# A change to a kernel

A Trainium2 kernel in Tile for eight cores. Each change is traced through the code before it is run; then its result is given, and at the end why.

## The reference

~~~python
import numpy as np
import jax
import jax.numpy as jnp
def _softmax(x, axis=-1):
    return jax.nn.softmax(x, axis=axis)
def _gelu(x):
    return jax.nn.gelu(x, approximate=True)
def _silu(x):
    return jax.nn.silu(x)
def _sigmoid(x):
    return jax.nn.sigmoid(x)
def _layernorm(x, axis=-1, eps=1e-05):
    m = jnp.mean(x, axis=axis, keepdims=True)
    v = jnp.var(x, axis=axis, keepdims=True)
    return (x - m) / jnp.sqrt(v + eps)
def _scatter_add(tgt, idx, src, axis=0):
    return tgt.at[idx].add(src)
def _segment_sum(src, seg, n):
    return jax.ops.segment_sum(src, seg, n)
kernel_name = 'mk_seq_preln_d1_jaxref_r4_77cb8c'
def setup_float32(seed: int=0):
    np.random.seed(seed)
    _w = jnp.asarray
    def _L0_attn_setup():
        import jax, jax.numpy as jnp
        import numpy as np
        BLOCK = 64
        EPS = 1e-06
        def _silu(x):
            return x * jax.nn.sigmoid(x)
        key = jax.random.key(0)
        k1, k2, k3, k4 = jax.random.split(key, 4)
        embed_dim, hidden_dim = (512, 512)
        b, n, h = (2, 1024, 16)
        x = jax.random.normal(k1, (b, n, embed_dim), dtype=jnp.float32)
        slope_rate = jax.random.uniform(k2, (h, 1, 1), dtype=jnp.float32, minval=0.01, maxval=1.0)
        W_qkvu = jax.random.normal(k3, (4 * hidden_dim, embed_dim), dtype=jnp.float32) / np.sqrt(embed_dim)
        W_out = jax.random.normal(k4, (embed_dim, hidden_dim), dtype=jnp.float32) / np.sqrt(hidden_dim)
        return {'x': x, 'slope_rate': slope_rate, 'W_qkvu': W_qkvu, 'W_out': W_out}
    _L0_attn_in = _L0_attn_setup()
    def _L0_ffn_setup():
        import jax, jax.numpy as jnp
        import numpy as np
        HIDDEN = 512
        INTER = 1408
        B, S = (2, 512)
        def _ternary(key, shape):
            return jax.random.randint(key, shape, -1, 2).astype(jnp.float32)
        key = jax.random.key(0)
        ks = jax.random.split(key, 7)
        x = jax.random.normal(ks[0], (B, S, HIDDEN), dtype=jnp.float32)
        gate_w = _ternary(ks[1], (INTER, HIDDEN))
        up_w = _ternary(ks[2], (INTER, HIDDEN))
        down_w = _ternary(ks[3], (HIDDEN, INTER))
        gate_s = jax.random.uniform(ks[4], (INTER,), minval=0.01, maxval=0.1, dtype=jnp.float32)
        up_s = jax.random.uniform(ks[5], (INTER,), minval=0.01, maxval=0.1, dtype=jnp.float32)
        down_s = jax.random.uniform(ks[6], (HIDDEN,), minval=0.01, maxval=0.1, dtype=jnp.float32)
        return {'x': x, 'gate_w': gate_w, 'up_w': up_w, 'down_w': down_w, 'gate_s': gate_s, 'up_s': up_s, 'down_s': down_s}
    _L0_ffn_in = _L0_ffn_setup()
    _d = {'L0_attn_x': _L0_attn_in['x'], 'L0_attn_slope_rate': _L0_attn_in['slope_rate'], 'L0_attn_W_qkvu': _L0_attn_in['W_qkvu'], 'L0_attn_W_out': _L0_attn_in['W_out'], 'L0_ffn_gate_w': _L0_ffn_in['gate_w'], 'L0_ffn_up_w': _L0_ffn_in['up_w'], 'L0_ffn_down_w': _L0_ffn_in['down_w'], 'L0_ffn_gate_s': _L0_ffn_in['gate_s'], 'L0_ffn_up_s': _L0_ffn_in['up_s'], 'L0_ffn_down_s': _L0_ffn_in['down_s']}
    _x0 = _d['L0_attn_x']
    _d['L0_attn_x'] = jax.random.normal(jax.random.fold_in(jax.random.key(0), 1), (4, 1024, 512), dtype=_x0.dtype)
    del _x0
    return _d
def reference_float32(L0_attn_x, L0_attn_slope_rate, L0_attn_W_qkvu, L0_attn_W_out, L0_ffn_gate_w, L0_ffn_up_w, L0_ffn_down_w, L0_ffn_gate_s, L0_ffn_up_s, L0_ffn_down_s):
    def _L0_attn_ref(x, slope_rate, W_qkvu, W_out):
        import jax, jax.numpy as jnp
        import numpy as np
        BLOCK = 64
        EPS = 1e-06
        def _silu(x):
            return x * jax.nn.sigmoid(x)
        b, n, embed_dim = x.shape
        h = slope_rate.shape[0]
        hidden_dim = W_qkvu.shape[0] // 4
        d = hidden_dim // h
        NB = n // BLOCK
        qkvu = x @ W_qkvu.T
        q, k, v, u = jnp.split(qkvu, 4, axis=-1)
        def to_heads(t):
            return t.reshape(b, n, h, d).transpose(0, 2, 1, 3)
        q = _silu(to_heads(q))
        k = _silu(to_heads(k))
        v = to_heads(v)
        s = slope_rate
        arr = jnp.arange(1, BLOCK + 1, dtype=x.dtype)
        q_decay = jnp.exp(-s * arr[:, None])
        k_decay = jnp.exp(-s * (BLOCK - arr[:, None]))
        idx = arr[:, None] - arr[None, :]
        diag_decay = jnp.exp(jnp.where(idx >= 0, -s * idx, -jnp.inf))
        block_decay = jnp.exp(-s * BLOCK)
        def blk(t):
            return t.reshape(b, h, NB, BLOCK, d).transpose(2, 0, 1, 3, 4)
        qb, kb, vb = (blk(q), blk(k), blk(v))
        def step(kv, inp):
            qi, ki, vi = inp
            qkv_none_diag = jnp.einsum('bhmd,bhde->bhme', qi * q_decay, kv)
            qk = jnp.einsum('bhmd,bhsd->bhms', qi, ki) * diag_decay
            qkv_diag = jnp.einsum('bhms,bhse->bhme', qk, vi)
            kv_new = block_decay * kv + jnp.einsum('bhsd,bhse->bhde', ki * k_decay, vi)
            return (kv_new, qkv_none_diag + qkv_diag)
        kv0 = jnp.zeros((b, h, d, d), dtype=jnp.float32)
        _, outs = jax.lax.scan(step, kv0, (qb, kb, vb))
        o = outs.transpose(1, 2, 0, 3, 4).reshape(b, h, n, d)
        o = o.transpose(0, 2, 1, 3).reshape(b, n, hidden_dim)
        o = o * jax.lax.rsqrt(jnp.mean(o * o, axis=-1, keepdims=True) + EPS)
        o = u * o
        return o @ W_out.T
    def _L0_ffn_ref(x, gate_w, up_w, down_w, gate_s, up_s, down_s):
        import jax, jax.numpy as jnp
        import numpy as np
        HIDDEN = 512
        INTER = 1408
        B, S = (2, 512)
        def _ternary(key, shape):
            return jax.random.randint(key, shape, -1, 2).astype(jnp.float32)
        b, s, h = x.shape
        xf = x.reshape(b * s, h)
        g = jnp.einsum('th,ih->ti', xf, gate_w) * gate_s
        u = jnp.einsum('th,ih->ti', xf, up_w) * up_s
        hdn = jax.nn.silu(g) * u
        out = jnp.einsum('ti,hi->th', hdn, down_w) * down_s
        return out.reshape(b, s, -1)
    x = L0_attn_x
    x = x + _L0_attn_ref(_layernorm(x, axis=-1), L0_attn_slope_rate, L0_attn_W_qkvu, L0_attn_W_out)
    x = x + _L0_ffn_ref(_layernorm(x, axis=-1), L0_ffn_gate_w, L0_ffn_up_w, L0_ffn_down_w, L0_ffn_gate_s, L0_ffn_up_s, L0_ffn_down_s)
    return x
_drawn_inputs = setup_float32
def setup_float32(seed=0):
    import zlib
    import numpy as np
    out = dict(_drawn_inputs(seed))
    spreads = {}
    factors = {}
    for name, (base, spread) in spreads.items():
        noise = np.random.default_rng([zlib.crc32(name.encode()), seed]).standard_normal(out[name].shape)
        drawn = base * np.exp(spread * noise) if base else spread * noise
        out[name] = jnp.asarray(drawn.astype(out[name].dtype))
    for name, factor in factors.items():
        out[name] = (out[name] * factor).astype(out[name].dtype)
    return out
def setup_inputs():
    return {k: jnp.asarray(v).astype(jnp.bfloat16) for k, v in setup_float32(0).items()}
def reference(**inputs):
    out = reference_float32(**{k: v.astype(jnp.float32) for k, v in inputs.items()})
    return jax.tree.map(lambda v: v.astype(jnp.bfloat16), out)
~~~

## The kernel

This version passes the check below.

~~~python
from contextlib import ExitStack
from concourse import bass, mybir
from concourse.libnrt import PhysicalAddress, logical_to_physical_core_id
from concourse.replica_groups import get_dma_mask_from_physical
BF = mybir.dt.bfloat16
F32 = mybir.dt.float32
ALU = mybir.AluOpType
ACT = mybir.ActivationFunctionType
POOL = mybir.EngineType.Pool
SP = mybir.EngineType.SP
ALL8 = ("core_a", "core_b", "hbm")
ARMS = 256
ENGINES = {mybir.EngineType.PE, mybir.EngineType.Activation, mybir.EngineType.DVE, POOL, SP}
def input_shard_spec():
    return {
        "L0_attn_x": (("core_a", "core_b"), "hbm", None),
        "L0_attn_W_out": (ALL8, None),
        "L0_ffn_gate_w": (None, ("core_b", "hbm")),
        "L0_ffn_up_w": (None, ("core_b", "hbm")),
        "L0_ffn_down_w": (ALL8, None),
        "L0_ffn_down_s": (ALL8,),
    }
def peer_of(arm, rank):
    logical = arm.logical - arm.logical % 8 + rank
    phys = logical_to_physical_core_id(logical, arm.node_id_4)
    return PhysicalAddress.from_phys(phys, arm.node_id_4)
def kernel(tc, ins, outs):
    nc = tc.nc
    out = outs[0]
    x_in = ins["L0_attn_x"]
    slope = ins["L0_attn_slope_rate"]
    wqkvu = ins["L0_attn_W_qkvu"]
    wout = ins["L0_attn_W_out"]
    gw, uw, dw = ins["L0_ffn_gate_w"], ins["L0_ffn_up_w"], ins["L0_ffn_down_w"]
    gs, us, ds_ = ins["L0_ffn_gate_s"], ins["L0_ffn_up_s"], ins["L0_ffn_down_s"]
    with ExitStack() as es:
        cp = es.enter_context(tc.sbuf_pool(name="const", bufs=1))
        wp = es.enter_context(tc.sbuf_pool(name="work", bufs=4))
        pp = es.enter_context(tc.psum_pool(name="pp", bufs=3))
        sp = es.enter_context(tc.psum_pool(name="sp", bufs=4))
        ap = es.enter_context(tc.psum_pool(name="ap", bufs=1))
        def ct(shape, dt, name, tag=None):
            return cp.tile(shape, dt, name=name, tag=tag or name)
        def ps(dt=F32, pool=pp):
            nm = {id(pp): "ps", id(sp): "sc", id(ap): "pa"}[id(pool)]
            return pool.tile([128, 512 if dt == F32 else 1024], dt, name=nm, tag=nm)
        ev1 = ct([128, 8, 512], BF, "ev1")
        ev2 = ct([128, 8, 1664], BF, "ev2")
        ev3 = ct([128, 8, 704], BF, "ev3")
        mine1 = ct([128, 512], BF, "mine1")
        mine2 = ct([128, 1664], BF, "mine2")
        mine3 = ct([128, 704], BF, "mine3")
        sin = ct([128, 128], BF, "sin")
        pieces = [(0, 0, 512), (1, 0, 512), (2, 0, 512), (3, 0, 256), (3, 256, 256)]
        gath = [ct([128, 8, n], BF, f"gath{i}") for i, (_, _, n) in enumerate(pieces)]
        nc.gpsimd.memset(sin[:], 0.0)
        cc = es.enter_context(
            tc.collective(
                replica_groups=[list(range(8))],
                shared_outs=[ev1[:], ev2[:], ev3[:], sin[:]] + [g[:] for g in gath],
                sems=4 + len(pieces),
            )
        )
        s_w1, s_w2, s_w3, s_st, *s_g = cc.sems
        es.enter_context(tc.manual_schedule(engines=ENGINES))
        groups = "R p f -> S p R f"
        nhalf = ct([128, 1], F32, "nhalf")
        nc.vector.memset(nhalf[:], -0.5)
        ones = ct([128, 1], BF, "ones")
        nc.vector.memset(ones[:], 1.0)
        warm = ct([128, 1], F32, "warm")
        nc.scalar.activation(warm[:], nhalf[:], ACT.Exp)
        slb = ct([128, 16], BF, "slb")
        nc.scalar.dma_start(
            slb[:], slope[:, :, :].rearrange("h a b -> (h a b)").partition_broadcast(128)
        )
        xs = ct([128, 4, 512], BF, "xs")
        xv = x_in[0].rearrange("(t p) f -> p t f", p=128)
        wk_n = ct([128, 4, 512], BF, "wk_n")
        wq_n = ct([128, 4, 512], BF, "wq_n")
        qview = wqkvu[0:512, :].rearrange("(m p) f -> p m f", p=128)
        kview = wqkvu[512:1024, :].rearrange("(m p) f -> p m f", p=128)
        for t0, t1 in ((0, 1), (1, 2), (2, 4)):
            nc.sync.dma_start(xs[:, t0:t1, :], xv[:, t0:t1, :])
        for h in range(2):
            nc.scalar.dma_start(wk_n[:, 2 * h : 2 * h + 2, :], kview[:, 2 * h : 2 * h + 2, :])
        vu = ct([128, 512], BF, "vu")
        gu_n = ct([128, 11, 128], BF, "gu_n")
        wo_n = ct([64, 512], BF, "wo_n")
        dw_n = ct([64, 1408], BF, "dw_n")
        gus = ct([22, 128], BF, "gus")
        dsc = ct([64, 1], BF, "dsc")
        for arm in tc.SwitchCoreId([SP], n=ARMS):
            r = arm.logical % 8
            nc.sync.dma_start(vu[:], wqkvu[1024 + r * 128 : 1152 + r * 128, :])
            nc.sync.dma_start(wq_n[:], qview)
            nc.sync.dma_start(gu_n[:], (gw if r < 4 else uw)[:, :].rearrange("(j p) f -> p j f", p=128))
        nc.sync.dma_start(wo_n[:], wout[:, :])
        nc.sync.dma_start(dsc[:], ds_[:].unsqueeze(1))
        nc.sync.dma_start(dw_n[:], dw[:, :])
        nc.sync.dma_start(gus[0:11, :], gs[:].rearrange("(j p) -> j p", p=128))
        nc.sync.dma_start(gus[11:22, :], us[:].rearrange("(j p) -> j p", p=128))
        ident = ct([128, 128], BF, "ident")
        nc.gpsimd.memset(ident[:], 0.0)
        nc.gpsimd.affine_select(
            out=ident[:], in_=ident[:], compare_op=ALU.not_equal, fill=1.0,
            base=0, pattern=[[-1, 128]], channel_multiplier=1,
        )
        idx = ct([128, 128], F32, "idx")
        nc.gpsimd.iota(idx[:], pattern=[[1, 128]], base=0, channel_multiplier=-1,
                       allow_small_or_imprecise_dtypes=True)
        nc.gpsimd.tensor_scalar_max(idx[:], idx[:], 0.0)
        mp1 = ct([128, 128], F32, "mp1")
        nc.gpsimd.iota(mp1[:], pattern=[[1, 128]], base=1, channel_multiplier=0,
                       allow_small_or_imprecise_dtypes=True)
        rem = ct([128, 1], F32, "rem")
        nc.gpsimd.iota(rem[:], pattern=[[1, 1]], base=127, channel_multiplier=-1,
                       allow_small_or_imprecise_dtypes=True)
        coff = ct([128, 4], F32, "coff")
        nc.gpsimd.iota(coff[:], pattern=[[128, 4]], base=0, channel_multiplier=0,
                       allow_small_or_imprecise_dtypes=True)
        arg = ct([128, 1552], F32, "arg")
        dec = ct([128, 16, 128], BF, "dec")
        qdec = ct([128, 4, 128], BF, "qdec")
        nsl = ct([128, 16], F32, "nsl")
        nsp = ct([128, 4], F32, "nsp")
        lamf = ct([128, 16], F32, "lamf")
        lam = lamf[:].rearrange("p (c g) -> p c g", c=4)
        kdec = ct([128, 16], F32, "kdec")
        mask = dec[:]
        nc.vector.tensor_scalar_mul(nsl[:], slb[:], -1.0)
        nslv = nsl[:].rearrange("p (g j) -> p j g", j=4)
        for h in range(8):
            nc.scalar.activation(mask[:, h, :], idx[:], ACT.Exp, scale=nsl[:, h : h + 1])
        def mask_arg(h0, h1):
            nc.gpsimd.tensor_tensor(
                arg[:, (h0 - 8) * 128 : (h1 - 8) * 128].rearrange("p (h m) -> p h m", m=128),
                idx[:].unsqueeze(1).to_broadcast([128, h1 - h0, 128]),
                nsl[:, h0:h1].unsqueeze(2).to_broadcast([128, h1 - h0, 128]), ALU.mult)
        def mask_exp(h0, h1):
            nc.scalar.activation(mask[:, h0:h1, :],
                                 arg[:, (h0 - 8) * 128 : (h1 - 8) * 128].rearrange("p (h m) -> p h m", m=128),
                                 ACT.Exp)
        def mask_tri(h0, h1):
            nc.gpsimd.affine_select(
                out=mask[:, h0:h1, :], in_=mask[:, h0:h1, :], compare_op=ALU.is_ge, fill=0.0,
                base=0, pattern=[[0, h1 - h0], [1, 128]], channel_multiplier=-1,
            )
        def decay_args():
            for j in range(4):
                nc.gpsimd.tensor_copy(nsp[32 * j : 32 * j + 32, :], nslv[32 * j : 32 * j + 32, j, :])
            nc.gpsimd.tensor_tensor(
                arg[:, 1024:1536].rearrange("p (g m) -> p g m", g=4),
                mp1[:].unsqueeze(1).to_broadcast([128, 4, 128]),
                nsp[:].unsqueeze(2).to_broadcast([128, 4, 128]), ALU.mult)
            nc.gpsimd.tensor_tensor(
                arg[:, 1536:1552].rearrange("p (c g) -> p c g", c=4),
                coff[:].unsqueeze(2).to_broadcast([128, 4, 4]),
                nsp[:].unsqueeze(1).to_broadcast([128, 4, 4]), ALU.mult)
        def decay_exps():
            nc.scalar.activation(qdec[:].rearrange("p g m -> p (g m)"), arg[:, 1024:1536], ACT.Exp)
            nc.scalar.activation(lamf[:], arg[:, 1536:1552], ACT.Exp)
            nc.scalar.activation(kdec[:], nsl[:], ACT.Exp, scale=rem[:])
        def evac(eng, dst, src):
            if eng == "v":
                nc.vector.tensor_copy(dst, src)
            else:
                nc.scalar.copy(dst, src)
        def transpose4(src, dst, eng, pool=None):
            p = ps(BF, pool or pp)
            for k in range(4):
                nc.tensor.transpose(
                    p[:, k * 128 : k * 128 + 128], src[:, k * 128 : k * 128 + 128], ident[:]
                )
            evac(eng, dst, p[:, 0:512].rearrange("p (k f) -> p k f", k=4))
        def ln_stats(src):
            st = wp.tile([128, 6], F32, name="st", tag="st")
            mv = wp.tile([128, 2], F32, name="mv", tag="mv")
            rs = wp.tile([128, 1], F32, name="rs", tag="rs")
            nc.vector.bn_stats(st[:], src)
            nc.vector.bn_aggr(mv[:], st[:])
            nc.gpsimd.tensor_scalar_add(rs[:], mv[:, 1:2], 1e-5)
            nc.gpsimd.tensor_tensor(rs[:], rs[:], nhalf[:], ALU.pow)
            return mv, rs
        def ln_apply(src, mv, rs):
            xn = wp.tile([128, 512], BF, name="xn", tag="xn")
            nc.vector.tensor_scalar(xn[:], src, mv[:, 0:1], rs[:], ALU.subtract, ALU.mult)
            return xn
        xT = ct([128, 4, 512], BF, "xT")
        wkT = ct([128, 4, 512], BF, "wkT")
        wqT = ct([128, 4, 512], BF, "wqT")
        msl = [slice(m * 128, m * 128 + 128) for m in range(4)]
        mask_arg(8, 12)
        s1 = [None] * 4
        s1[0] = ln_stats(xs[:, 0, :])
        s1[1] = ln_stats(xs[:, 1, :])
        xn0 = ln_apply(xs[:, 0, :], *s1[0])
        transpose4(wk_n[:, 0, :], wkT[:, :, msl[0]], "s", sp)
        transpose4(wk_n[:, 1, :], wkT[:, :, msl[1]], "s", sp)
        mask_exp(8, 12)
        transpose4(xn0, xT[:, :, msl[0]], "s")
        s1[2] = ln_stats(xs[:, 2, :])
        xn1 = ln_apply(xs[:, 1, :], *s1[1])
        transpose4(wk_n[:, 2, :], wkT[:, :, msl[2]], "s", sp)
        transpose4(wk_n[:, 3, :], wkT[:, :, msl[3]], "s", sp)
        s1[3] = ln_stats(xs[:, 3, :])
        transpose4(xn1, xT[:, :, msl[1]], "v")
        m1 = mine1[:].rearrange("p (k f) -> p k f", k=4)
        transpose4(vu, m1, "s")
        mask_arg(12, 16)
        decay_args()
        inc1 = cc.remote_dma_broadcast_einops(ev1[:], mine1[:], remote_sem=s_w1, repeat=groups)
        cc.wait_inc(s_w1, inc1, acquire=[ev1[:]])
        xn2 = ln_apply(xs[:, 2, :], *s1[2])
        transpose4(xn2, xT[:, :, msl[2]], "v")
        xn3 = ln_apply(xs[:, 3, :], *s1[3])
        for m in range(2):
            transpose4(wq_n[:, m, :], wqT[:, :, msl[m]], "v", sp)
        transpose4(xn3, xT[:, :, msl[3]], "v")
        mask_exp(12, 16)
        decay_exps()
        warm2 = ct([128, 1], F32, "warm2")
        nc.scalar.activation(warm2[:], nhalf[:], ACT.Silu)
        for m in range(2, 4):
            transpose4(wq_n[:, m, :], wqT[:, :, msl[m]], "v", sp)
        for h in range(0, 16, 4):
            mask_tri(h, h + 4)
        kT = ct([128, 4, 512], BF, "kT")
        qT = ct([128, 4, 512], BF, "qT")
        qd = ct([128, 4, 512], BF, "qd")
        uT = ct([128, 4, 512], BF, "uT", "wq_n")
        vN = ct([128, 4, 512], BF, "vN")
        kd = ct([128, 4, 512], BF, "kd")
        def proj(w, dst, g):
            p = ps()
            for k in range(4):
                nc.tensor.matmul(p[:], lhsT=w[:, k, msl[g]], rhs=xT[:, k, :],
                                 start=k == 0, stop=k == 3)
            nc.scalar.activation(dst[:, g, :], p[:], ACT.Silu)
        def qdecay(g):
            nc.gpsimd.tensor_tensor(
                qd[:, g, :].rearrange("p (c m) -> p c m", c=4),
                qT[:, g, :].rearrange("p (c m) -> p c m", c=4),
                qdec[:, g, :].unsqueeze(1).to_broadcast([128, 4, 128]), ALU.mult)
        gusT = ct([128, 22], F32, "gusT")
        dsf = ct([64, 1], F32, "dsf")
        dd = ct([64, 64], BF, "dd")
        def share2():
            p = ps()
            for k in range(4):
                nc.tensor.matmul(p[:, k * 64 : k * 64 + 64], lhsT=wo_n[:, msl[k]],
                                 rhs=ident[0:64, 0:64], start=True, stop=True)
            nc.scalar.copy(mine2[:, 1408:1664], p[:, 0:256])
            for j0, j1 in ((0, 6), (6, 11)):
                p = ps(BF)
                for j in range(j0, j1):
                    nc.tensor.transpose(p[:, (j - j0) * 128 : (j - j0) * 128 + 128],
                                        gu_n[:, j, :], ident[:])
                nc.scalar.copy(mine2[:, j0 * 128 : j1 * 128], p[:, 0 : (j1 - j0) * 128])
            inc2 = cc.remote_dma_broadcast_einops(ev2[:], mine2[:], remote_sem=s_w2, repeat=groups)
            cc.wait_inc(s_w2, inc2, acquire=[ev2[:]])
        def share3():
            p = ps(BF)
            nc.tensor.transpose(p[:, 0:22], gus[:], ident[0:22, 0:22])
            nc.scalar.copy(gusT[:], p[:, 0:22])
            for j0, j1 in ((0, 8), (8, 11)):
                p = ps()
                for j in range(j0, j1):
                    nc.tensor.matmul(p[:, (j - j0) * 64 : (j - j0) * 64 + 64],
                                     lhsT=dw_n[:, j * 128 : j * 128 + 128],
                                     rhs=dd[:], start=True, stop=True)
                nc.scalar.copy(mine3[:, j0 * 64 : j1 * 64], p[:, 0 : (j1 - j0) * 64])
        def send3():
            inc3 = cc.remote_dma_broadcast_einops(ev3[:], mine3[:], remote_sem=s_w3, repeat=groups)
            cc.wait_inc(s_w3, inc3, acquire=[ev3[:]])
        P = [None] * 16
        def scores(g):
            banks = [ps(pool=sp) for _ in range(4)]
            for c in range(4):
                for j in range(4):
                    sl_ = slice(32 * j, 32 * j + 32)
                    nc.tensor.matmul(banks[j][:, msl[c]], lhsT=kT[sl_, g, msl[c]],
                                     rhs=qT[sl_, g, msl[c]], start=True, stop=True)
            for j in range(4):
                pt = cp.tile([128, 4, 128], BF, name="P", tag=f"P{4 * g + j}")
                src = banks[j][:].rearrange("p (c m) -> p c m", c=4)
                if j % 2:
                    raw = wp.tile([128, 4, 128], BF, name="raw", tag="raw", bufs=2)
                    nc.scalar.copy(raw[:], src)
                    src = raw[:]
                nc.vector.tensor_tensor(
                    pt[:], src, mask[:, 4 * g + j, :].unsqueeze(1).to_broadcast([128, 4, 128]),
                    ALU.mult)
                P[4 * g + j] = pt
        def vproj(t):
            p = ps()
            for k in range(4):
                nc.tensor.matmul(p[:], lhsT=xT[:, k, msl[t]], rhs=ev1[:, 0:4, msl[k]],
                                 start=k == 0, stop=k == 3)
            nc.scalar.copy(vN[:, t, :], p[:])
        def kdecay(t):
            p = ps(BF)
            for g in range(4):
                nc.tensor.transpose(p[:, msl[g]], kT[:, g, msl[t]], ident[:])
            nc.vector.tensor_tensor(
                kd[:, t, :].rearrange("p (h d) -> p h d", h=16),
                p[:, 0:512].rearrange("p (h d) -> p h d", h=16),
                kdec[:].unsqueeze(2).to_broadcast([128, 16, 32]), ALU.mult)
        proj(wkT, kT, 0)
        proj(wqT, qT, 0)
        proj(wkT, kT, 1)
        scores(0)
        qdecay(0)
        proj(wqT, qT, 1)
        share2()
        proj(wkT, kT, 2)
        scores(1)
        qdecay(1)
        nc.gpsimd.tensor_copy(dsf[:], dsc[:])
        nc.gpsimd.tensor_scalar_mul(dd[:], ident[0:64, 0:64], dsf[:, 0:1])
        proj(wqT, qT, 2)
        proj(wkT, kT, 3)
        vproj(0)
        scores(2)
        qdecay(2)
        kdecay(0)
        vproj(1)
        kdecay(1)
        vproj(2)
        kdecay(2)
        vproj(3)
        kdecay(3)
        pa = ps(pool=ap)
        L = ct([128, 4, 128], F32, "L")
        fs = ct([128, 128], BF, "fs")
        tmp = ct([128, 128], F32, "tmp")
        nc.gpsimd.memset(L[:, 0, :], 0.0)
        def b3(a):
            return a.rearrange("p (g e) -> p g e", g=4)
        def states(c):
            for g in range(4):
                for j in range(4):
                    h = 4 * g + j
                    nc.tensor.matmul(
                        pa[32 * j : 32 * j + 32, c * 128 + g * 32 : c * 128 + g * 32 + 32],
                        lhsT=kd[:, c, h * 32 : h * 32 + 32], rhs=vN[:, c, h * 32 : h * 32 + 32],
                        start=True, stop=True)
        proj(wqT, qT, 3)
        qdecay(3)
        for c in range(4):
            states(c)
        nc.vector.tensor_copy(L[:, 1, :], pa[:, msl[0]])
        lam1 = lam[:, 1, :].unsqueeze(2).to_broadcast([128, 4, 32])
        for c in range(1, 4):
            nc.vector.tensor_tensor(b3(tmp[:]), b3(L[:, c, :]), lam1, ALU.mult)
            dst = L[:, c + 1, :] if c < 3 else fs[:]
            nc.vector.tensor_tensor(dst, tmp[:], pa[:, msl[c]], ALU.add)
        for arm in tc.SwitchCoreId([POOL], n=ARMS):
            r = arm.logical % 8
            if r % 2 == 0:
                to = peer_of(arm, r + 1)
                cc.remote_dma(sin[:], fs[:], remote_sem=s_st, pid=to.pnc, routing_id=to.rid,
                              dma_engine_mask=get_dma_mask_from_physical(arm.pa.phys, to.phys))
            else:
                cc.wait_inc(s_st, 16, acquire=[sin[:]])
        scores(3)
        def uproj(half, g):
            hs = slice(half * 256, half * 256 + 256)
            p = ps()
            for k in range(4):
                nc.tensor.matmul(p[:, 0:256], lhsT=ev1[:, 4 + g, msl[k]], rhs=xT[:, k, hs],
                                 start=k == 0, stop=k == 3)
            nc.scalar.mul(uT[:, g, hs], p[:, 0:256], 512.0 ** 0.5)
        for g in range(4):
            uproj(0, g)
        share3()
        send3()
        S = ct([128, 4, 128], F32, "S")
        Sb = ct([128, 4, 128], BF, "Sb")
        nc.vector.tensor_tensor(
            S[:].rearrange("p c (g e) -> p c g e", g=4),
            b3(sin[:]).unsqueeze(1).to_broadcast([128, 4, 4, 32]),
            lam.unsqueeze(3).to_broadcast([128, 4, 4, 32]), ALU.mult)
        nc.vector.tensor_tensor(Sb[:], S[:], L[:], ALU.add)
        uo = ct([128, 4, 512], BF, "uo", "wkT")
        osq = ct([128, 4, 512], BF, "osq", "kd")
        x1 = ct([128, 4, 512], F32, "x1")
        x2T = ct([128, 4, 512], BF, "x2T", "wqT")
        po = [ps(pool=sp) for _ in range(4)]
        def av(c):
            for g in range(4):
                for j in range(4):
                    h = 4 * g + j
                    nc.tensor.matmul(po[c][32 * j : 32 * j + 32, msl[g]],
                                     lhsT=vN[:, c, h * 32 : h * 32 + 32], rhs=P[h][:, c, :],
                                     start=g == 0, stop=False)
        def inter(c):
            for g in range(4):
                for j in range(4):
                    sl_ = slice(32 * j, 32 * j + 32)
                    nc.tensor.matmul(po[c][sl_, msl[g]],
                                     lhsT=Sb[sl_, c, g * 32 : g * 32 + 32], rhs=qd[sl_, g, msl[c]],
                                     start=False, stop=g == 3,
                                     tile_position=(32 * j, 32 * j))
            pv = po[c][:].rearrange("p (g m) -> p g m", g=4)
            nc.scalar.activation(osq[:, :, msl[c]], pv, ACT.Square)
        def gated(c):
            pv = po[c][:].rearrange("p (g m) -> p g m", g=4)
            nc.vector.tensor_tensor(uo[:, :, msl[c]], pv, uT[:, :, msl[c]], ALU.mult)
        rmss = [None] * 4
        def rms(t):
            pr = ps(pool=ap)
            for g in range(4):
                nc.tensor.matmul(pr[:, 0:1], lhsT=osq[:, g, msl[t]], rhs=ones[:],
                                 start=g == 0, stop=g == 3)
            r = wp.tile([128, 1], F32, name="rms", tag="rms")
            nc.vector.tensor_scalar_add(r[:], pr[:, 0:1], 512e-6)
            nc.gpsimd.tensor_tensor(r[:], r[:], nhalf[:], ALU.pow)
            rmss[t] = r
        lnd = [None] * 4
        def outproj(t):
            p = ps()
            for g in range(4):
                nc.tensor.matmul(p[:], lhsT=uo[:, g, msl[t]],
                                 rhs=ev2[:, :, 1408 + g * 64 : 1408 + g * 64 + 64],
                                 start=g == 0, stop=g == 3)
            return p
        def resid(t, p):
            nc.vector.scalar_tensor_tensor(x1[:, t, :], p[:], rmss[t][:], xs[:, t, :],
                                           ALU.mult, ALU.add)
        def stats2(t):
            lnd[t] = ln_stats(x1[:, t, :])
        def ln2(t):
            lnd[t] = ln_apply(x1[:, t, :], *lnd[t])
        def trans2(t):
            transpose4(lnd[t], x2T[:, :, msl[t]], "s")
        av(0)
        av(1)
        inter(0)
        inter(1)
        gated(0)
        gated(1)
        rms(0)
        rms(1)
        p0 = outproj(0)
        p1 = outproj(1)
        resid(0, p0)
        stats2(0)
        for g in range(4):
            uproj(1, g)
        av(2)
        av(3)
        resid(1, p1)
        ln2(0)
        stats2(1)
        inter(2)
        inter(3)
        gated(2)
        ln2(1)
        trans2(0)
        trans2(1)
        gated(3)
        hd = ct([128, 11, 512], BF, "hd")
        def gate_up(t0, n, j):
            hs = slice(t0 * 128, t0 * 128 + n)
            p = ps(pool=sp)
            for w in range(2):
                for k in range(4):
                    nc.tensor.matmul(p[:, w * n : w * n + n],
                                     lhsT=ev2[:, 4 * w + k, j * 128 : j * 128 + 128],
                                     rhs=x2T[:, k, hs], start=k == 0, stop=k == 3)
            sg = wp.tile([128, n], BF, name="sg", tag=f"sg{n}")
            nc.scalar.activation(sg[:], p[:, 0:n], ACT.Silu, scale=gusT[:, j : j + 1])
            nc.vector.scalar_tensor_tensor(hd[:, j, hs], p[:, n : 2 * n], gusT[:, 11 + j : 12 + j],
                                           sg[:], ALU.mult, ALU.mult)
        ov = out[:, :, :].rearrange("b (h t p) f -> p t (b h) f", h=2, t=4)
        def down(i):
            t, c0, n = pieces[i]
            p = ps()
            for j in range(11):
                nc.tensor.matmul(p[:, 0:n], lhsT=hd[:, j, msl[t]],
                                 rhs=ev3[:, c0 // 64 : (c0 + n) // 64, j * 64 : j * 64 + 64],
                                 start=j == 0, stop=j == 10)
            y = wp.tile([128, n], BF, name="y", tag=f"y{i}", bufs=1)
            nc.vector.tensor_tensor(y[:], p[:, 0:n], x1[:, t, c0 : c0 + n], ALU.add)
            for arm in tc.SwitchCoreId([POOL, SP], n=ARMS):
                r = arm.logical % 8
                to = peer_of(arm, 0)
                if r != 0:
                    cc.remote_dma(gath[i][:, r, :], y[:], remote_sem=s_g[i], pid=to.pnc,
                                  routing_id=to.rid,
                                  dma_engine_mask=get_dma_mask_from_physical(arm.pa.phys, to.phys))
                else:
                    n_in = 0
                    for q in range(1, 8):
                        n_in += bin(get_dma_mask_from_physical(
                            peer_of(arm, q).phys, arm.pa.phys)).count("1")
                    cc.wait_inc(s_g[i], n_in, acquire=[gath[i][:]])
                    nc.sync.dma_start(ov[:, t, 0, c0 : c0 + n], y[:])
                    nc.sync.dma_start(ov[:, t, 1:8, c0 : c0 + n], gath[i][:, 1:8, :])
        pend = {}
        for j in range(11):
            gate_up(0, 256, j)
            if j == 0:
                rms(2)
                pend[2] = outproj(2)
            elif j == 1:
                resid(2, pend[2])
                stats2(2)
                rms(3)
                pend[3] = outproj(3)
            elif j == 2:
                resid(3, pend[3])
                ln2(2)
                stats2(3)
            elif j == 4:
                ln2(3)
                trans2(2)
            elif j == 6:
                trans2(3)
        down(0)
        down(1)
        for j in range(11):
            gate_up(2, 128, j)
        down(2)
        for j in range(11):
            gate_up(3, 128, j)
        down(3)
        down(4)
~~~

## The check

Each version is built for the chip and then run in the instruction-level simulator with its race detector on. The run must end, and the outputs must be finite and agree with the reference within bounds. A version can fail by a data race, a semaphore race, a deadlock, NaN or inf, wrong values, a read of memory that it has not written, or a refusal by the build. The simulator fills memory that was never written with NaN and refuses most reads of bytes that still belong to an earlier tile. Tile gives a tile its slot at its first write; tiles of one tag take their slots in the order in which the code first writes them, while other ready work may be reordered; a deadlock over slots is found when the kernel is built.

## Change 1, to the kernel above

~~~diff
--- before.py
+++ after.py
@@ -70,33 +70,62 @@
         nc.vector.memset(ones[:], 1.0)
         warm = ct([128, 1], F32, "warm")
         nc.scalar.activation(warm[:], nhalf[:], ACT.Exp)
-        slb = ct([128, 16], BF, "slb")
-        nc.scalar.dma_start(
-            slb[:], slope[:, :, :].rearrange("h a b -> (h a b)").partition_broadcast(128)
-        )
         xs = ct([128, 4, 512], BF, "xs")
         xv = x_in[0].rearrange("(t p) f -> p t f", p=128)
         wk_n = ct([128, 4, 512], BF, "wk_n")
         wq_n = ct([128, 4, 512], BF, "wq_n")
         qview = wqkvu[0:512, :].rearrange("(m p) f -> p m f", p=128)
         kview = wqkvu[512:1024, :].rearrange("(m p) f -> p m f", p=128)
-        for t0, t1 in ((0, 1), (1, 2), (2, 4)):
-            nc.sync.dma_start(xs[:, t0:t1, :], xv[:, t0:t1, :])
-        for h in range(2):
-            nc.scalar.dma_start(wk_n[:, 2 * h : 2 * h + 2, :], kview[:, 2 * h : 2 * h + 2, :])
+        slh = ct([16, 1], BF, "slh")
+        slb = ct([128, 16], BF, "slb")
+        fd = ct([16, 256], BF, "fd")
+        mask = ct([128, 16, 128], BF, "mask")
+        qdec = ct([128, 4, 128], BF, "qdec")
+        nc.sync.dma_start(slh[:], slope[:, :, 0])
+        nc.sync.dma_start(xs[:, 0, :], xv[:, 0, :])
+        nc.sync.dma_start(
+            slb[:], slope[:, :, :].rearrange("h a b -> (h a b)").partition_broadcast(128)
+        )
+        nc.sync.dma_start(xs[:, 1, :], xv[:, 1, :])
+        nc.sync.dma_start(wk_n[:, 0:2, :], kview[:, 0:2, :])
+        nc.sync.dma_start(xs[:, 2:4, :], xv[:, 2:4, :])
+        nc.sync.dma_start(wk_n[:, 2:4, :], kview[:, 2:4, :])
+        dist = ct([16, 129], F32, "dist")
+        nc.gpsimd.iota(dist[:], pattern=[[-1, 129]], base=128, channel_multiplier=0,
+                       allow_small_or_imprecise_dtypes=True)
+        nc.gpsimd.memset(fd[:, 129:256], 0.0)
+        nslh = ct([16, 1], F32, "nslh")
+        nc.vector.tensor_scalar_mul(nslh[:], slh[:], -1.0)
+        nc.scalar.activation(fd[:, 0:129], dist[:], ACT.Exp, scale=nslh[:])
+        fdd = tc.dram_tile([16, 256], BF, name="fdd")
         vu = ct([128, 512], BF, "vu")
         gu_n = ct([128, 11, 128], BF, "gu_n")
         wo_n = ct([64, 512], BF, "wo_n")
         dw_n = ct([64, 1408], BF, "dw_n")
         gus = ct([22, 128], BF, "gus")
         dsc = ct([64, 1], BF, "dsc")
+        def load_mask(g):
+            src = fdd[:]
+            nc.sync.dma_start(
+                mask[:, 4 * g : 4 * g + 4, :],
+                bass.AP(src.tensor, src.offset + 4 * g * 256 + 1, [[1, 128], [256, 4], [1, 128]]))
         for arm in tc.SwitchCoreId([SP], n=ARMS):
             r = arm.logical % 8
             nc.sync.dma_start(vu[:], wqkvu[1024 + r * 128 : 1152 + r * 128, :])
             nc.sync.dma_start(wq_n[:], qview)
             nc.sync.dma_start(gu_n[:], (gw if r < 4 else uw)[:, :].rearrange("(j p) f -> p j f", p=128))
+        nc.sync.dma_start(fdd[:], fd[:])
+        load_mask(0)
         nc.sync.dma_start(wo_n[:], wout[:, :])
+        load_mask(1)
         nc.sync.dma_start(dsc[:], ds_[:].unsqueeze(1))
+        for j in range(4):
+            src = fdd[:]
+            nc.sync.dma_start(
+                qdec[32 * j : 32 * j + 32, :, :],
+                bass.AP(src.tensor, src.offset + j * 256, [[0, 32], [1024, 4], [1, 128]]))
+        load_mask(2)
+        load_mask(3)
         nc.sync.dma_start(dw_n[:], dw[:, :])
         nc.sync.dma_start(gus[0:11, :], gs[:].rearrange("(j p) -> j p", p=128))
         nc.sync.dma_start(gus[11:22, :], us[:].rearrange("(j p) -> j p", p=128))
@@ -106,61 +135,29 @@
             out=ident[:], in_=ident[:], compare_op=ALU.not_equal, fill=1.0,
             base=0, pattern=[[-1, 128]], channel_multiplier=1,
         )
-        idx = ct([128, 128], F32, "idx")
-        nc.gpsimd.iota(idx[:], pattern=[[1, 128]], base=0, channel_multiplier=-1,
-                       allow_small_or_imprecise_dtypes=True)
-        nc.gpsimd.tensor_scalar_max(idx[:], idx[:], 0.0)
-        mp1 = ct([128, 128], F32, "mp1")
-        nc.gpsimd.iota(mp1[:], pattern=[[1, 128]], base=1, channel_multiplier=0,
-                       allow_small_or_imprecise_dtypes=True)
         rem = ct([128, 1], F32, "rem")
         nc.gpsimd.iota(rem[:], pattern=[[1, 1]], base=127, channel_multiplier=-1,
                        allow_small_or_imprecise_dtypes=True)
         coff = ct([128, 4], F32, "coff")
         nc.gpsimd.iota(coff[:], pattern=[[128, 4]], base=0, channel_multiplier=0,
                        allow_small_or_imprecise_dtypes=True)
-        arg = ct([128, 1552], F32, "arg")
-        dec = ct([128, 16, 128], BF, "dec")
-        qdec = ct([128, 4, 128], BF, "qdec")
         nsl = ct([128, 16], F32, "nsl")
-        nsp = ct([128, 4], F32, "nsp")
+        larg = ct([128, 16], F32, "larg")
         lamf = ct([128, 16], F32, "lamf")
         lam = lamf[:].rearrange("p (c g) -> p c g", c=4)
-        kdec = ct([128, 16], F32, "kdec")
-        mask = dec[:]
-        nc.vector.tensor_scalar_mul(nsl[:], slb[:], -1.0)
+        kdec = ct([128, 16], BF, "kdec")
+        nc.gpsimd.tensor_scalar_mul(nsl[:], slb[:], -1.0)
         nslv = nsl[:].rearrange("p (g j) -> p j g", j=4)
-        for h in range(8):
-            nc.scalar.activation(mask[:, h, :], idx[:], ACT.Exp, scale=nsl[:, h : h + 1])
-        def mask_arg(h0, h1):
+        for j in range(4):
+            sl_ = slice(32 * j, 32 * j + 32)
             nc.gpsimd.tensor_tensor(
-                arg[:, (h0 - 8) * 128 : (h1 - 8) * 128].rearrange("p (h m) -> p h m", m=128),
-                idx[:].unsqueeze(1).to_broadcast([128, h1 - h0, 128]),
-                nsl[:, h0:h1].unsqueeze(2).to_broadcast([128, h1 - h0, 128]), ALU.mult)
-        def mask_exp(h0, h1):
-            nc.scalar.activation(mask[:, h0:h1, :],
-                                 arg[:, (h0 - 8) * 128 : (h1 - 8) * 128].rearrange("p (h m) -> p h m", m=128),
-                                 ACT.Exp)
-        def mask_tri(h0, h1):
-            nc.gpsimd.affine_select(
-                out=mask[:, h0:h1, :], in_=mask[:, h0:h1, :], compare_op=ALU.is_ge, fill=0.0,
-                base=0, pattern=[[0, h1 - h0], [1, 128]], channel_multiplier=-1,
-            )
-        def decay_args():
-            for j in range(4):
-                nc.gpsimd.tensor_copy(nsp[32 * j : 32 * j + 32, :], nslv[32 * j : 32 * j + 32, j, :])
-            nc.gpsimd.tensor_tensor(
-                arg[:, 1024:1536].rearrange("p (g m) -> p g m", g=4),
-                mp1[:].unsqueeze(1).to_broadcast([128, 4, 128]),
-                nsp[:].unsqueeze(2).to_broadcast([128, 4, 128]), ALU.mult)
-            nc.gpsimd.tensor_tensor(
-                arg[:, 1536:1552].rearrange("p (c g) -> p c g", c=4),
-                coff[:].unsqueeze(2).to_broadcast([128, 4, 4]),
-                nsp[:].unsqueeze(1).to_broadcast([128, 4, 4]), ALU.mult)
-        def decay_exps():
-            nc.scalar.activation(qdec[:].rearrange("p g m -> p (g m)"), arg[:, 1024:1536], ACT.Exp)
-            nc.scalar.activation(lamf[:], arg[:, 1536:1552], ACT.Exp)
-            nc.scalar.activation(kdec[:], nsl[:], ACT.Exp, scale=rem[:])
+                larg[sl_, :].rearrange("p (c g) -> p c g", c=4),
+                coff[sl_, :].unsqueeze(2).to_broadcast([32, 4, 4]),
+                nslv[sl_, j, :].unsqueeze(1).to_broadcast([32, 4, 4]), ALU.mult)
+        nc.scalar.activation(kdec[:], nsl[:], ACT.Exp, scale=rem[:])
+        nc.scalar.activation(lamf[:], larg[:], ACT.Exp)
+        warm2 = ct([128, 1], F32, "warm2")
+        nc.scalar.activation(warm2[:], nhalf[:], ACT.Silu)
         def evac(eng, dst, src):
             if eng == "v":
                 nc.vector.tensor_copy(dst, src)
@@ -190,41 +187,31 @@
         wkT = ct([128, 4, 512], BF, "wkT")
         wqT = ct([128, 4, 512], BF, "wqT")
         msl = [slice(m * 128, m * 128 + 128) for m in range(4)]
-        mask_arg(8, 12)
         s1 = [None] * 4
         s1[0] = ln_stats(xs[:, 0, :])
         s1[1] = ln_stats(xs[:, 1, :])
         xn0 = ln_apply(xs[:, 0, :], *s1[0])
+        s1[2] = ln_stats(xs[:, 2, :])
+        xn1 = ln_apply(xs[:, 1, :], *s1[1])
         transpose4(wk_n[:, 0, :], wkT[:, :, msl[0]], "s", sp)
         transpose4(wk_n[:, 1, :], wkT[:, :, msl[1]], "s", sp)
-        mask_exp(8, 12)
-        transpose4(xn0, xT[:, :, msl[0]], "s")
-        s1[2] = ln_stats(xs[:, 2, :])
-        xn1 = ln_apply(xs[:, 1, :], *s1[1])
+        transpose4(xn0, xT[:, :, msl[0]], "v")
         transpose4(wk_n[:, 2, :], wkT[:, :, msl[2]], "s", sp)
-        transpose4(wk_n[:, 3, :], wkT[:, :, msl[3]], "s", sp)
         s1[3] = ln_stats(xs[:, 3, :])
         transpose4(xn1, xT[:, :, msl[1]], "v")
         m1 = mine1[:].rearrange("p (k f) -> p k f", k=4)
         transpose4(vu, m1, "s")
-        mask_arg(12, 16)
-        decay_args()
         inc1 = cc.remote_dma_broadcast_einops(ev1[:], mine1[:], remote_sem=s_w1, repeat=groups)
         cc.wait_inc(s_w1, inc1, acquire=[ev1[:]])
         xn2 = ln_apply(xs[:, 2, :], *s1[2])
+        transpose4(wk_n[:, 3, :], wkT[:, :, msl[3]], "s", sp)
         transpose4(xn2, xT[:, :, msl[2]], "v")
         xn3 = ln_apply(xs[:, 3, :], *s1[3])
-        for m in range(2):
-            transpose4(wq_n[:, m, :], wqT[:, :, msl[m]], "v", sp)
+        transpose4(wq_n[:, 0, :], wqT[:, :, msl[0]], "s", sp)
+        transpose4(wq_n[:, 1, :], wqT[:, :, msl[1]], "s", sp)
         transpose4(xn3, xT[:, :, msl[3]], "v")
-        mask_exp(12, 16)
-        decay_exps()
-        warm2 = ct([128, 1], F32, "warm2")
-        nc.scalar.activation(warm2[:], nhalf[:], ACT.Silu)
         for m in range(2, 4):
             transpose4(wq_n[:, m, :], wqT[:, :, msl[m]], "v", sp)
-        for h in range(0, 16, 4):
-            mask_tri(h, h + 4)
         kT = ct([128, 4, 512], BF, "kT")
         qT = ct([128, 4, 512], BF, "qT")
         qd = ct([128, 4, 512], BF, "qd")
@@ -241,7 +228,7 @@
             nc.gpsimd.tensor_tensor(
                 qd[:, g, :].rearrange("p (c m) -> p c m", c=4),
                 qT[:, g, :].rearrange("p (c m) -> p c m", c=4),
-                qdec[:, g, :].unsqueeze(1).to_broadcast([128, 4, 128]), ALU.mult)
+                qdec[:, g, ::-1].unsqueeze(1).to_broadcast([128, 4, 128]), ALU.mult)
         gusT = ct([128, 22], F32, "gusT")
         dsf = ct([64, 1], F32, "dsf")
         dd = ct([64, 64], BF, "dd")
@@ -289,7 +276,7 @@
                     nc.scalar.copy(raw[:], src)
                     src = raw[:]
                 nc.vector.tensor_tensor(
-                    pt[:], src, mask[:, 4 * g + j, :].unsqueeze(1).to_broadcast([128, 4, 128]),
+                    pt[:], src, mask[:, 4 * g + j, ::-1].unsqueeze(1).to_broadcast([128, 4, 128]),
                     ALU.mult)
                 P[4 * g + j] = pt
         def vproj(t):
@@ -326,10 +313,6 @@
         kdecay(0)
         vproj(1)
         kdecay(1)
-        vproj(2)
-        kdecay(2)
-        vproj(3)
-        kdecay(3)
         pa = ps(pool=ap)
         L = ct([128, 4, 128], F32, "L")
         fs = ct([128, 128], BF, "fs")
@@ -345,16 +328,28 @@
                         pa[32 * j : 32 * j + 32, c * 128 + g * 32 : c * 128 + g * 32 + 32],
                         lhsT=kd[:, c, h * 32 : h * 32 + 32], rhs=vN[:, c, h * 32 : h * 32 + 32],
                         start=True, stop=True)
-        proj(wqT, qT, 3)
-        qdecay(3)
-        for c in range(4):
-            states(c)
-        nc.vector.tensor_copy(L[:, 1, :], pa[:, msl[0]])
         lam1 = lam[:, 1, :].unsqueeze(2).to_broadcast([128, 4, 32])
-        for c in range(1, 4):
+        def chain(c):
+            if c == 0:
+                nc.vector.tensor_copy(L[:, 1, :], pa[:, msl[0]])
+                return
             nc.vector.tensor_tensor(b3(tmp[:]), b3(L[:, c, :]), lam1, ALU.mult)
             dst = L[:, c + 1, :] if c < 3 else fs[:]
             nc.vector.tensor_tensor(dst, tmp[:], pa[:, msl[c]], ALU.add)
+        states(0)
+        chain(0)
+        vproj(2)
+        kdecay(2)
+        states(1)
+        chain(1)
+        vproj(3)
+        kdecay(3)
+        states(2)
+        chain(2)
+        proj(wqT, qT, 3)
+        states(3)
+        chain(3)
+        qdecay(3)
         for arm in tc.SwitchCoreId([POOL], n=ARMS):
             r = arm.logical % 8
             if r % 2 == 0:
@@ -440,23 +435,23 @@
         inter(1)
         gated(0)
         gated(1)
+        for g in range(4):
+            uproj(1, g)
         rms(0)
         rms(1)
         p0 = outproj(0)
         p1 = outproj(1)
         resid(0, p0)
         stats2(0)
-        for g in range(4):
-            uproj(1, g)
-        av(2)
-        av(3)
         resid(1, p1)
         ln2(0)
         stats2(1)
+        av(2)
+        av(3)
         inter(2)
         inter(3)
+        ln2(1)
         gated(2)
-        ln2(1)
         trans2(0)
         trans2(1)
         gated(3)
@@ -515,11 +510,10 @@
                 stats2(3)
             elif j == 4:
                 ln2(3)
-                trans2(2)
-            elif j == 6:
-                trans2(3)
         down(0)
+        trans2(2)
         down(1)
+        trans2(3)
         for j in range(11):
             gate_up(2, 128, j)
         down(2)
~~~

### Trace

1. The diff, in order.
- Loads: the `slb`, `xs` and `wk_n` loads now all go through SP. `slh` [16,1], `fd` [16,256], `dist` [16,129], `nslh` and a DRAM tile `fdd` are new. `mask` and `qdec` are filled by DMA.
- Decay: `idx`, `mp1`, `arg`, `dec`, `nsp` and the mask helpers go. `larg` is new, `kdec` becomes bf16, and `warm2` moves up.
- Front end: transposes are reordered and some evacuations change engine.
- `qdecay` and `scores` read `qdec` and `mask` with `::-1`.
- States: `states(c)` and the new `chain(c)` are interleaved with `vproj` and `kdecay` (bank `pa`).
- Tail: `uproj(1, g)` comes earlier; `av(2)`, `av(3)` come later; `ln2(1)` precedes `gated(2)`; `trans2(2)` and `trans2(3)` move behind `down(0)` and `down(1)`.

2. Contents of `fd`. The iota has base 128, step -1 and 129 entries, so `dist[h,i] = 128-i`, from 128 down to 0. `activation(fd[:, 0:129], dist[:], ACT.Exp, scale=nslh[:])` gives exp(-s_h(128-i)). `memset(fd[:, 129:256], 0.0)` covers the rest: 129+127 = 256 columns, all written before `dma_start(fdd[:], fd[:])`. `nslh` comes from `slh`, whose source `slope[:, :, 0]` is [16,1]. Every byte has a writer.

3. Does the mask pattern select the right entries? The source is `src.offset + 4 * g * 256 + 1` with `[[1, 128], [256, 4], [1, 128]]`. Partition p, head h, column m' read row h at i = 1+p+m'. Under `::-1`, column m takes m' = 127-m, so i = 128+p-m.
- p=0, m=0: i=128, distance 0, value 1.
- p=0, m=127: i=1, distance 127.
- p=5, m=60: i=73, distance 55 = m-p.
- p=1, m=0: i=129, value 0.
- p=127, m=0: i=255, value 0.
The last address is 15*256+255 = 4095, the final element of `fdd`. The triangle that `mask_tri` made is now in the zeros. Values and bounds both hold.

4. `qdec`. The source is `src.offset + j * 256` with `[[0, 32], [1024, 4], [1, 128]]`. Partition group j, block g reads row 4g+j, entries 0..127. Reversed, m takes i = 127-m, distance m+1: m=0 gives 1, m=127 gives 128. That matches the removed `mp1` product. The four j cover all 128 partitions. A source may repeat elements, and each destination element is named once.

5. Can `fdd` be read before it lands? The Trainium skill on DMA states that a shared queue does not order two dependent DMAs; only the completion semaphore does. Thus SP position alone is not enough. The write names `fdd[:]`, and each read builds an AP on `src.tensor` taken from that same tile, after the write in program order. Tile records RAW dependencies by access and generates the waits, and the read carries the same tensor with its true range. What remains is that a hand-built AP must be seen by that tracking; the printed lines give the tracker the tensor and the range.

6. Does SP stall in a cycle? SP waits at the `fdd` store for ACT. ACT's Exp needs `nslh`, that needs `slh`, the first SP load, issued earlier. The Pool memset of `fd` waits on nothing later on SP. `vu`, `wq_n` and `gu_n` are issued before the store. No loop exists.

7. `larg` and `lamf`. For each j the Pool writes `larg[sl_]` as [32,4,4] = `coff[sl_]`·`nslv[sl_, j, :]`; both inputs sit on the same 32 partitions as the output, in SBUF. After four trips all 128x16 elements exist before `activation(lamf[:], larg[:], ACT.Exp)`. The layout (c g) matches `lam`. `kdec` in bf16 adds rounding of about 0.4% at most to factors whose product is stored in bf16 anyway.

8. Are reversed operands legal? `mask[..., ::-1]` is a VectorE input and `qdec[..., ::-1]` a Pool input, both in SBUF, with an element step of -1 along the partition and dim 0 intact. The skill's VectorE page lists step ±1 among the fast-mode conditions, so a negative step is an ordinary pattern there. Only inputs are reversed, so no write order matters.

9. Front-end slots. `sc` (4 banks): wk0, wk1, wk2, wk3, wq0, wq1, wq2, wq3. `ps` (3): xn0, xn1, vu, xn2, xn3. PE order: wk0, wk1, xn0, wk2, xn1, vu, wk3, xn2, wq0, wq1, xn3, wq2, wq3. DVE evacuates xn0, xn1, xn2, xn3, wq2, wq3; ACT wk0, wk1, wk2, vu, wk3, wq0, wq1. Both follow PE order. DVE applies 0 and 1 before evacuating xn0, and apply 2 waits only on Pool work for `s1[2]`, which precedes the `s_w1` wait in the code. Four `mv`, `rs` and `xn` buffers hold four tiles.

10. The `pa` bank. `states(0)` writes columns 0:128 in all four quadrants, `chain(0)` reads them on DVE, and `states(1)` then writes columns 128:256 of the same bank. Does PE collide with DVE? Unordered, it would. Tile's bank tracker serialises two engines on one bank within a tensor, disjoint columns included. PE at `states(1)` then waits for DVE `chain(0)`, which waits only for `states(0)` and earlier DVE work; `kdecay(2)`'s transposes already sit ahead on PE. Each matmul has `start=True, stop=True`, so cleared bits lose no sum. `tmp` and `L` pass through DVE in order c=1, 2, 3; `fs` is written at c=3, before the Pool switch reads it.

11. `wqT` is last read by `proj(wqT, qT, 3)`, still ahead of `x2T`; `kd` by `states(3)`, ahead of `osq`. `qdecay(3)` stands before the Pool's `s_st` wait, so `qd` needs no peer.

12. Tail. `uproj(1, g)` fills `uT` half 1 before `gated(2)`; its four `ps` tiles are released by ACT, then p0 and p1 take two slots. `rms(1)` waits for DVE's add on `rms(0)`, queued before `resid(0)`. `po[2]` and `po[3]` are still first written after `po[0]` and `po[1]`. DVE's `ln2(1)` waits on Pool's pow, which is free of PE's later work. PE's transposes in `trans2(0)` follow `inter(3)`, which needs no later DVE step.

13. `trans2(2)` and `trans2(3)` stand before `gate_up(2, 128, j)`, which reads columns 256:384; `gate_up(0, 256, j)` and `down(0)`, `down(1)` touch only tokens 0:256. The transpose slot in `ps` waits for DVE's add in `down`, not for Pool's `s_g` wait. Semaphore counts are untouched.

14. Weighing. No certain fault was found. The riskiest access is the hand-built read of `fdd`, closed by `bass.AP(src.tensor, ...)` on the tile that `nc.sync.dma_start(fdd[:], fd[:])` wrote earlier. If the forecast fails, an untracked DRAM dependency is the likeliest way. The expectation is a pass.

Verdict before the run: it passes the check (chance of passing: 83 in 100).

### Result

The version passed the check.

## Why change 1 passed

A near version gave wrong values:

~~~text
AssertionError: relative error 2.876130e-01 > 2e-2
assert 0.2876129758784701 < 0.02
~~~

From that version to this one:

~~~diff
--- before.py
+++ after.py
@@ -91,11 +91,11 @@
         nc.sync.dma_start(xs[:, 2:4, :], xv[:, 2:4, :])
         nc.sync.dma_start(wk_n[:, 2:4, :], kview[:, 2:4, :])
-        dist = ct([16, 128], F32, "dist")
-        nc.gpsimd.iota(dist[:], pattern=[[-1, 128]], base=127, channel_multiplier=0,
+        dist = ct([16, 129], F32, "dist")
+        nc.gpsimd.iota(dist[:], pattern=[[-1, 129]], base=128, channel_multiplier=0,
                        allow_small_or_imprecise_dtypes=True)
-        nc.gpsimd.memset(fd[:, 128:256], 0.0)
+        nc.gpsimd.memset(fd[:, 129:256], 0.0)
         nslh = ct([16, 1], F32, "nslh")
         nc.vector.tensor_scalar_mul(nslh[:], slh[:], -1.0)
-        nc.scalar.activation(fd[:, 0:128], dist[:], ACT.Exp, scale=nslh[:])
+        nc.scalar.activation(fd[:, 0:129], dist[:], ACT.Exp, scale=nslh[:])
         fdd = tc.dram_tile([16, 256], BF, name="fdd")
         vu = ct([128, 512], BF, "vu")
@@ -109,5 +109,5 @@
             nc.sync.dma_start(
                 mask[:, 4 * g : 4 * g + 4, :],
-                bass.AP(src.tensor, src.offset + 4 * g * 256, [[1, 128], [256, 4], [1, 128]]))
+                bass.AP(src.tensor, src.offset + 4 * g * 256 + 1, [[1, 128], [256, 4], [1, 128]]))
         for arm in tc.SwitchCoreId([SP], n=ARMS):
             r = arm.logical % 8
@@ -124,5 +124,5 @@
             nc.sync.dma_start(
                 qdec[32 * j : 32 * j + 32, :, :],
-                bass.AP(src.tensor, src.offset + j * 256 + 128, [[0, 32], [1024, 4], [1, 128]]))
+                bass.AP(src.tensor, src.offset + j * 256, [[0, 32], [1024, 4], [1, 128]]))
         load_mask(2)
         load_mask(3)
@@ -229,5 +229,5 @@
                 qd[:, g, :].rearrange("p (c m) -> p c m", c=4),
                 qT[:, g, :].rearrange("p (c m) -> p c m", c=4),
-                qdec[:, g, :].unsqueeze(1).to_broadcast([128, 4, 128]), ALU.mult)
+                qdec[:, g, ::-1].unsqueeze(1).to_broadcast([128, 4, 128]), ALU.mult)
         gusT = ct([128, 22], F32, "gusT")
         dsf = ct([64, 1], F32, "dsf")
~~~

The near version broke at the one shared table: the causal mask and the query decay are both cut from `fdd`, so one offset or direction decides the values.

`dist` holds 128 down to 0 in 129 entries, and zeros follow from entry 129. `qdec` reads entries 0 to 127 of row 4g+j (`src.offset + j * 256`, step 1024 per g). Through `qdec[:, g, ::-1]`, column m takes entry 127-m, distance m+1, that is 1 to 128: the form of `q_decay` in the reference, whose block has 64 tokens, carried over this kernel's chunk of 128.

The near version had 128 entries, distances 127 to 0, and `memset(fd[:, 128:256], 0.0)`. Its `qdec` read started at `j * 256 + 128`, so it took entries 128 to 255, all zeros. `qd` then became zero and `inter(c)` added nothing: the carried state was lost while the values stayed finite. That fits `relative error 2.876130e-01 > 2e-2`.

The mask did not differ: the near version read entry p+m', distance 127-(p+m'); this one reads 1+p+m', distance 128-(1+p+m'), the same, with zeros beyond.

The rule comes from the code: each read window must cover the entries whose distances its user needs.

On a chip. No chip run of this version is shown, and a pass in the simulator leaves that open.

The trace in hindsight. The forecast was right. Step 4 decided it, recounting `qdec` to distances 1 to 128; steps 2 and 3 hold when recounted.

Step 11 is false in "before the Pool's `s_st` wait", and step 13 in "Pool's `s_g` wait": by default `wait_inc` only declares that a semaphore will gain a count, executes nothing and holds no engine. Later accesses of `sin`, or of `gath[i]`, wait for the count. Their conclusions stand. Step 13 also says that the transpose slot in `ps` waits for DVE's add in `down`; that holds for `trans2(3)` only. With three slots, `trans2(2)` needs just the slot of `outproj(2)`, which `resid(2)` on DVE has freed.

Step 5 rested on the builder tracking a hand-built `bass.AP` on `src.tensor`. That was partly a guess, and the passing run, with its race detector on, settles it for the simulator. Step 14 ranked that read riskiest, while the near run's fault lay in the window of `qdec`.

To carry over. When a change replaces computed decay factors with windows cut from one table, write out the first and last table entry that each user gets, after any reversal, and compare the distances with the reference's formula at the kernel's own chunk length.
